# A change to a kernel

A Trainium2 kernel in raw Bass. Each change is traced through the code before it is run; then its result is given, and at the end why.

## The inputs

From the reference program:

~~~python
kernel_name = 'mk_seq_preln_d2_jaxref_r4_2d83eb'
~~~

The reference program's inputs, by name, type and shape:

~~~text
L0_attn_x: float32 [2, 1024, 512]
L0_attn_Wq: float32 [16, 512, 32]
L0_attn_bq: float32 [16, 32]
L0_attn_Wk: float32 [16, 512, 32]
L0_attn_bk: float32 [16, 32]
L0_attn_Wv: float32 [16, 512, 32]
L0_attn_bv: float32 [16, 32]
L0_attn_Wo: float32 [512, 512]
L0_attn_bo: float32 [512]
L0_ffn_gate_w: float32 [32, 512]
L0_ffn_w_gate_proj: float32 [32, 192, 512]
L0_ffn_w_up_proj: float32 [32, 192, 512]
L0_ffn_w_down_proj: float32 [32, 512, 192]
L1_attn_w_in: float32 [2048, 512]
L1_attn_w_param: float32 [2064, 512]
L1_attn_w_out: float32 [512, 1024]
L1_ffn_lut: float32 [16]
L1_ffn_gate_idx: int32 [1376, 512]
L1_ffn_up_idx: int32 [1376, 512]
L1_ffn_down_idx: int32 [512, 1376]
~~~

## The kernel

This version passes the check below. Parts that the changes do not touch are left out, as marked.

~~~python
import concourse.bass as bass
from concourse import mybir
from contextlib import ExitStack
F32 = mybir.dt.float32
I32 = mybir.dt.int32
ALU = mybir.AluOpType
ACT = mybir.ActivationFunctionType
AX = mybir.AxisListType
P = 128
N_TOK = 2048
D = 512
KD = D // P
TILES = N_TOK // P
# ... lines 14 to 21 left out
HEADS = 16
DH = D // HEADS
BATCH = 2
T = N_TOK // BATCH
TB = T // P
SCALE = DH ** -0.5
# ... lines 28 to 35 left out
    def sem(name):
        taken.append(nc.alloc_semaphore(name))
        return taken[-1]
# ... lines 39 to 65 left out
def layernorm_transposed(nc, name, x_res, x_hi, x_lo, ident, weights, x_loaded=None, rows_out=None, addends=None):
    Q = 4
    QT = TILES // Q
    width = max(src.free_size() for src, _, _ in weights)
    assert len(weights) <= TILES
    with ExitStack() as ctx:
        sb = lambda n, s: ctx.enter_context(nc.sbuf_tensor(f"{name}_{n}", s, F32))
        XB = 4 if rows_out is not None else 2
        stats, mv, xn = sb("stats", [P, TILES, 6]), sb("mv", [P, TILES, 2]), sb("xn", [P, XB, D])
        second = sb("second", [P, TILES, D]) if addends is not None else None
        var_eps, std, rstd = sb("var_eps", [P, TILES]), sb("std", [P, TILES]), sb("rstd", [P, TILES])
        stage = [sb(f"stage{b}", [P, width]) for b in range(2)]
        ps = [ctx.enter_context(nc.psum_tensor(f"{name}_tps{b}", [P, KD, P], F32)) for b in range(2)]
        sem = semaphores(ctx, nc)
# ... lines 80 to 89 left out
        def staged(n):
# ... lines 91 to 116 left out
        def _(dve):
# ... lines 118 to 132 left out
            def low_part(i):
                dve.wait_ge(hi_done, i + 1)
                toks = slice(i * P, (i + 1) * P)
# ... lines 136 to 183 left out
def attention(nc, x_res, x_loaded, ident, w, b_qk, b_v, wo, bo, w_raw, w_split):
    qk = {n: nc.dram_tensor(f"{n}_parts", (HEADS, 2, DH, N_TOK), F32).ap() for n in "qk"}
    with ExitStack() as ctx:
        inv_sums = nc.dram_tensor("inv_sums", (HEADS, N_TOK), F32).ap()
        v_rows = ctx.enter_context(nc.sbuf_tensor("v_rows", [P, TILES, D], F32))
        yT = nc.dram_tensor("yT", (HEADS, DH, N_TOK), F32).ap()
        all_sums = nc.dram_tensor("prob_sums", (HEADS, N_TOK), F32).ap()
        wo_hi = ctx.enter_context(nc.sbuf_tensor("wo_hi", [P, KD, D], F32R))
        wo_lo = ctx.enter_context(nc.sbuf_tensor("wo_lo", [P, KD, D], F32R))
        with ExitStack() as inner:
            x_hi = inner.enter_context(nc.sbuf_tensor("a_x_hi", [P, KD, N_TOK], F32R))
            x_lo = inner.enter_context(nc.sbuf_tensor("a_x_lo", [P, KD, N_TOK], F32R))
            w_hi = inner.enter_context(nc.sbuf_tensor("w_qkv_hi", [P, KD, 3 * D], F32R))
            w_lo = inner.enter_context(nc.sbuf_tensor("w_qkv_lo", [P, KD, 3 * D], F32R))
# ... lines 198 to 204 left out
def project_qkv(nc, x_hi, x_lo, w_hi, w_lo, b_qk, b_v, qk, v_rows):
    MT = 2 * D // P
    HT = P // DH
    BUFS = 4
    with ExitStack() as ctx:
        sb = lambda n, s, dt=F32: ctx.enter_context(nc.sbuf_tensor(n, s, dt))
        bias, bias_v = sb("b_qk_sb", [P, MT]), sb("b_v_sb", [P, D])
        hi, lo = sb("qk_hi", [P, 2, GROUP], F32R), sb("qk_lo", [P, 2, GROUP], F32R)
        ps = [ctx.enter_context(nc.psum_tensor(f"qk_ps{i}", [P, GROUP], F32)) for i in range(BUFS)]
        ps_v = [ctx.enter_context(nc.psum_tensor(f"v_ps{i}", [P, D], F32)) for i in range(2)]
        sem = nc.alloc_semaphore
# ... lines 216 to 220 left out
        def _(pe):
            with pe.Fori(0, GROUPS) as g:
                for m in range(MT):
                    pe.wait_ge(lo_done, g * MT + m + 1)
                    toks = bass.ds(g * GROUP, GROUP)
# ... lines 226 to 239 left out
        def _(act):
# ... lines 241 to 243 left out
            with act.Fori(0, GROUPS) as g:
                for m in range(MT):
                    act.wait_ge(product, g * MT + m + 1)
                    act.wait_ge(stored[m % 2], (g * (MT // 2) + m // 2 + 1) * 32)
                    nc.scalar.activation(hi[:, m % 2, :], ps[m % BUFS][:, :], ACT.Identity, bias=bias[:, m:m + 1]).then_inc(hi_done, 1)
        @block.vector
        def _(dve):
            dve.sem_inc(lo_done, BUFS)
            with dve.Fori(0, GROUPS) as g:
                for m in range(MT):
                    dve.wait_ge(hi_done, g * MT + m + 1)
                    nc.vector.scalar_tensor_tensor(lo[:, m % 2, :], ps[m % BUFS][:, :], bias[:, m:m + 1],
                                                   hi[:, m % 2, :].bitcast(F32), ALU.add, ALU.subtract).then_inc(lo_done, 1)
            for i in range(TILES):
                dve.wait_ge(v_product, i + 1)
                nc.vector.tensor_tensor(v_rows[:, i, :], ps_v[i % 2][:, :], bias_v[:, :], ALU.add).then_inc(v_added, 1)
        @block.sync
        def _(sp):
            sp.dma_start(bias[:, :], b_qk).then_inc(bias_loaded, 16)
            sp.dma_start(bias_v[:, :], b_v.partition_broadcast(P)).then_inc(bias_loaded, 16)
            with sp.Fori(0, GROUPS) as g:
                for m in range(MT):
                    h0 = (m % (MT // 2)) * HT
                    dst = qk["qk"[m // (MT // 2)]]
                    sp.wait_ge(lo_done, g * MT + m + 1 + BUFS)
                    for part, buf in ((0, hi), (1, lo)):
                        sp.dma_start(dst[h0:h0 + HT, part, :, bass.ds(g * GROUP, GROUP)],
                                     buf[:, m % 2, :].bitcast(F32)).then_inc(stored[m % 2], 16)
# ... lines 272 to 492 stand in the diff
                        maxima(*after(it, e))
                    evacuate(it, e)
            maxima(0, 0)
            with dve.Fori(0, BODIES - 1) as it:
                body(it, False)
            body(BODIES - 1, True)
def output_projection(nc, x_res, yT, all_sums, inv_sums, wo_hi, wo_lo, bo):
    SUB = GROUP // P
    with ExitStack() as ctx:
        sb = lambda n, s, dt=F32: ctx.enter_context(nc.sbuf_tensor(n, s, dt))
# ... lines 503 to 505 left out
        bo_all, sums = sb("bo_all", [P, D]), sb("o_sums", [P, HEADS * N_TOK // P])
        HT = P // DH
        ps_o = [ctx.enter_context(nc.psum_tensor(f"o_ps_o{b}", [P, D], F32)) for b in range(SUB)]
        sem = nc.alloc_semaphore
# ... lines 510 to 515 left out
        def _(sp):
            rows = sums.shape[1]
            toks = lambda g: slice(g * GROUP, (g + 1) * GROUP)
            def load_y(g):
                for h in range(HT):
                    sp.dma_start(y[g % 2][h * DH:(h + 1) * DH, :, :], yT[h::HT, :, toks(g)].rearrange("k d t -> d k t")).then_inc(loaded[g % 2], 16)
            def load_inv(g):
                for h in range(HT):
                    sp.dma_start(inv[g % 2][h * DH:(h + 1) * DH, :, :], inv_sums[h::HT, toks(g)].partition_broadcast(DH)).then_inc(loaded[g % 2], 16)
            sp.dma_start(sums[:, :], all_sums.rearrange("h (a t) -> (h a) t", t=rows)).then_inc(sums_loaded, 16)
# ... lines 526 to 529 left out
            sp.dma_start(inv_sums.rearrange("h (a t) -> (h a) t", t=rows), sums[:, :]).then_inc(inv_stored, 16)
# ... lines 531 to 538 left out
        def _(pool):
            pool.wait_ge(bo_loaded, 16)
            with pool.Fori(0, TILES) as i:
                nc.gpsimd.tensor_tensor(x_res[:, bass.ds(i, 1), :], x_res[:, bass.ds(i, 1), :], bo_all[:, :], ALU.add).then_inc(bo_added, 1)
# ... lines 543 to 579 left out
EXPERTS = 32
TOP_K = 8
INTER_E = 192
REST_E = INTER_E - P
W_GU = KD * 2 * INTER_E
REST_W = D
W_RAW = W_GU + D + REST_W
HALF_W = W_GU + D
W_EXPERT = 2 * HALF_W + REST_W
# ... lines 589 to 592 left out
RING = 6
PADDED = N_TOK + P
BLOCK_COLS = 2
assert BLOCKS >= N_TOK * TOP_K // SLOTS + EXPERTS - 1 and BLOCKS <= BLOCK_COLS * P
def mixture_of_experts(nc, x_res, ident, gate_wT, w_split):
# ... lines 598 to 601 left out
    with ExitStack() as ctx:
        sb = lambda n, s, dt=F32: ctx.enter_context(nc.sbuf_tensor(n, s, dt))
        block_meta, token_of = sb("block_meta_sb", [1, 3 * BLOCK_COLS * P], I32), sb("token_of", [P, BLOCKS], I32)
        with ExitStack() as inner:
            sb_i = lambda n, s, dt=F32: inner.enter_context(nc.sbuf_tensor(n, s, dt))
            routing, chosen = sb_i("routing", [P, TILES, EXPERTS]), sb_i("chosen", [P, TILES, EXPERTS])
            zeros = sb_i("m_zeros", [P, PADDED])
# ... lines 609 to 618 left out
def route(nc, x_res, x_hi, x_lo, gw_hi, gw_lo, routing, chosen, ident, zeros, acc, x_rows, acc_ready, pads_ready):
    TAKEN = -3.0e38
    with ExitStack() as ctx:
        sb = lambda n, s: ctx.enter_context(nc.sbuf_tensor(n, s, F32))
        logits, shifted, weight = sb("logits", [P, TILES, EXPERTS]), sb("shifted", [P, TILES, EXPERTS]), sb("weight", [P, TILES, EXPERTS])
        rest = sb("rest", [P, TILES, EXPERTS])
# ... lines 625 to 627 left out
        ps = ctx.enter_context(nc.psum_tensor("ps_logits", [P, TILES, EXPERTS], F32))
        sem = nc.alloc_semaphore
        product, copied, turned, exp_done, step = sem("logits_done"), sem("logits_copied"), sem("logits_turned"), sem("r_exp_done"), sem("route_step")
# ... lines 631 to 684 left out
def dispatch(nc, routing, chosen, x_rows, meta, block_meta, token_of, pads_ready):
    E, C, RT, B = EXPERTS, BLOCK_COLS, 8, 3
    with ExitStack() as ctx:
        sb = lambda n, s, dt=F32: ctx.enter_context(nc.sbuf_tensor("d_" + n, s, dt))
        chosen_bf, before, ones = sb("chosen_bf", [P, TILES, E], BF16), sb("before", [P, P], BF16), sb("ones", [P, P], BF16)
        token_i, block_i, fill_i, turn_i = sb("token_i", [P, TILES], I32), sb("block_i", [P, C], I32), sb("fill_i", [P, PER_EXPERT], I32), sb("turn_i", [P, RT], I32)
        token, block_no, fill, turn_at, one = sb("token", [P, TILES]), sb("block_no", [P, C]), sb("fill", [P, PER_EXPERT]), sb("turn_at", [P, RT]), sb("one", [P, E])
# ... lines 692 to 706 left out
        sem = lambda n: new_sem("d_" + n)
# ... lines 708 to 752 left out
        def _(pe):
# ... lines 754 to 759 left out
            for i in range(TILES - 1):
                after = TILES - 1 - i
# ... lines 762 to 774 left out
        def _(dve):
# ... lines 776 to 816 left out
            nc.vector.reduce_sum(expert[:, :], past[:, :, :], AX.X).then_inc(planned, 1)
# ... lines 818 to 820 left out
            nc.vector.reduce_sum(order[:, :], past_used[:, :, :E - 1], AX.X).then_inc(planned, 1)
            nc.vector.reduce_sum(order_prev[:, :], prev_used[:, :, :E - 1], AX.X).then_inc(planned, 1)
# ... lines 823 to 826 left out
            nc.vector.reduce_sum(turns[:, :], turned_past[:, :, :], AX.X).then_inc(planned, 1)
# ... lines 828 to 830 left out
            nc.vector.scalar_tensor_tensor(meta_i[:, 1, :], turns[:, :], -float(RING), order[:, :], ALU.mult, ALU.add).then_inc(planned, 1)
            dve.wait_ge(planned, 20)
            nc.vector.tensor_scalar_mul(meta_i[:, 1, :], meta_i[:, 1, :], float(W_EXPERT)).then_inc(plan_ready, 1)
# ... lines 834 to 845 left out
            nc.vector.tensor_scalar(empty[:, :], ps_token[:, :], 0.0, pad_row[:, :], ALU.is_equal, ALU.mult).then_inc(pads_marked, 1)
            dve.wait_ge(pads_marked, 1)
            nc.vector.scalar_tensor_tensor(token_of[:, :], ps_token[:, :], -1.0, empty[:, :], ALU.add, ALU.add)
def experts(nc, ident, x_rows, acc, block_meta, token_of, w_split, acc_ready):
    U = 8
    TURNS = 4
    X_TURNS = 8
# ... lines 853 to 859 stand in the diff
        sb = lambda n, s, dt=F32: ctx.enter_context(nc.sbuf_tensor("m_" + n, s, dt))
        ring = sb("ring", [P, RING * W_EXPERT], F32R)
        xg = [sb(f"xg{b}", [P, ROW_W]) for b in range(X_TURNS)]
        x_hi, x_lo = [sb(f"xT_hi{b}", [P, KD, P], F32R) for b in range(2)], [sb(f"xT_lo{b}", [P, KD, P], F32R) for b in range(2)]
        silu, h = [sb(f"silu{b}", [P, INTER_E]) for b in range(2)], [sb(f"h{b}", [P, 2 * P]) for b in range(2)]
        h_hi, h_lo = [sb(f"hT_hi{b}", [P, 2, P], F32R) for b in range(2)], [sb(f"hT_lo{b}", [P, 2, P], F32R) for b in range(2)]
        y = [sb(f"y{b}", [P, D]) for b in range(TURNS)]
        pb = lambda n, s: [ctx.enter_context(nc.psum_tensor(f"m_ps_{n}{b}", s, F32)) for b in range(2)]
        ps_x, ps_u, ps_h, ps_y = pb("x", [P, KD, P]), pb("u", [P, 512]), pb("h", [P, 2, 2 * P]), pb("y", [P, D])
        sem = lambda n: nc.alloc_semaphore("m_" + n)
        w_loaded = [sem(f"w_loaded{b}") for b in range(U)]
        x_loaded, scattered = [sem(f"x_loaded{b}") for b in range(X_TURNS)], [sem(f"scattered{b}") for b in range(TURNS)]
        x_turned, x_hi_done, x_lo_done, up_done, silu_done, h_done, h_turned, h_hi_done, h_lo_done, down_done, y_done = [
            sem(n) for n in ("x_turned", "x_hi_done", "x_lo_done", "up_done", "silu_done", "h_done", "h_turned", "h_hi_done", "h_lo_done", "down_done",
                             "y_done")]
        block = ctx.enter_context(nc.Block())
        exists = lambda j: not isinstance(j, int) or 0 <= j < BLOCKS
        later = lambda j: not isinstance(j, int) or j > 0
        at = lambda it, b, d, n=TURNS: (it * U + b + d, (b + d) % n, it * (U // n) + (b + d) // n)
        @block.sync
        def _(sp):
            def load(it, b):
                j = it * U + b
                sp.wait_ge(down_done, j + 1)
                expert = sp.value_load(block_meta[0:1, bass.ds(j + EXPERT_AT, 1)], min_val=0, max_val=EXPERTS - 1)
                place = sp.value_load(block_meta[0:1, bass.ds(j + RING_AT, 1)], min_val=0, max_val=(RING - 1) * W_EXPERT)
                new = sp.value_load(block_meta[0:1, bass.ds(j + NEW_AT, 1)], min_val=0, max_val=1)
                sp.dma_start(ring[:, bass.ds(place, W_EXPERT)].bitcast(F32), w_split[bass.ds(expert, 1), :, :].rearrange("e p c -> p (e c)"),
                             cond=new, bounds_check="skip_entire_dma").then_inc(w_loaded[b], 16)
# ... lines 889 to 892 left out
        def _(pool):
            LAG = 6
# ... lines 895 to 900 left out
            def scatter(j):
                pool.wait_ge(y_done, j + 1)
# ... lines 903 to 1048 left out
DHEAD = 64
S_HEADS = 16
D_INNER = S_HEADS * DHEAD
M_TILES = S_HEADS + S_HEADS // 2 + D_INNER // P
CHUNK_TOK = P // S_HEADS
CHUNKS = N_TOK // CHUNK_TOK
SEQ_TOK = N_TOK // 2 // S_HEADS
STEPS = SEQ_TOK // CHUNK_TOK
SEQS = 4
S_TOK = SEQS * SEQ_TOK
S_GROUPS = N_TOK // S_TOK
def state_space(nc, x_res, ident, expert_sums, w_proj, w_dt, w_out, lut, idx, w_ffn):
    proj = nc.dram_tensor("proj", (M_TILES, P, N_TOK), F32).ap()
    z_dram = nc.dram_tensor("z_dt", (S_HEADS, N_TOK), F32).ap()
    cs_dram = nc.dram_tensor("log_decay", (CHUNKS, P), F32).ap()
# ... lines 1064 to 1067 left out
        mask = ctx.enter_context(nc.sbuf_tensor("scan_mask", [P, P], F32))
# ... lines 1069 to 1081 left out
        ps = [ctx.enter_context(nc.psum_tensor(f"ps_z{g}", [P, GROUP], F32)) for g in range(GROUPS)]
        sem = nc.alloc_semaphore
# ... lines 1084 to 1104 left out
def project_tiles(nc, x_hi, x_lo, w_proj, proj, ident, z_dram, cs_dram, csT, decay, a_chunk, mask, lut, idx, w_ffn):
    H = CHUNKS // P
    with ExitStack() as ctx:
        sb = lambda n, s, dt=F32: ctx.enter_context(nc.sbuf_tensor(n, s, dt))
        raw = [sb(f"s_raw{b}", [P, KD, P]) for b in range(2)]
        w_hi, w_lo = [sb(f"s_w_hi{b}", [P, KD, P], F32R) for b in range(2)], [sb(f"s_w_lo{b}", [P, KD, P], F32R) for b in range(2)]
        out = [sb(f"s_out{b}", [P, N_TOK]) for b in range(2)]
        ps = [ctx.enter_context(nc.psum_tensor(f"s_ps{g}", [P, GROUP], F32)) for g in range(GROUPS)]
# ... lines 1113 to 1116 left out
        sem = nc.alloc_semaphore
# ... lines 1118 to 1123 left out
        z, neg_abs, e, l, pos, la, cs, ones, cs_p = [sb("ld_" + n, [P, H, P]) for n in ("z", "neg_abs", "e", "l", "pos", "la", "cs", "ones", "cs_p")]
        order_int, order, order_col = sb("order_int", [P, P], I32), sb("order", [P, P]), sb("order_col", [P, 1])
        z_loaded, step, act_step, turned, cs_stored, numbered = [
            sem(n) for n in ("z_loaded", "decay_step", "decay_act_step", "decay_turned", "cs_stored", "positions_numbered")]
        ps_t, ps_l, ps_n = ps[0], ps[1], ps[2]
# ... lines 1129 to 1131 left out
            def load(m, b):
                sp.dma_start(raw[b][:, :, :], w_proj[bass.ds(m, 1), :, :].rearrange("m (k p) c -> p (m k) c", p=P)).then_inc(loaded[b], 16)
            def store(m, b):
                sp.dma_start(proj[bass.ds(m, 1), :, :].rearrange("m p t -> p (m t)"), out[b][:, :]).then_inc(stored[b], 16)
            def load_idx(m, b):
                sp.dma_start(idx_st[b][:, :], idx[bass.ds(m, 1), :, :].rearrange("c p j -> p (c j)")).then_inc(idx_loaded[b], 16)
            def body(it, final):
                for b in range(2):
                    m = it * 2 + b
                    if not final:
                        sp.wait_ge(lo_done, m + 1)
                        load(m + 2, b)
                    sp.wait_ge(out_done, (m + 2) * GROUPS)
                    sp.sem_inc(stores_begun, 1)
                    store(m, b)
                    sp.wait_ge(looked_up, m + 1)
                    sp.sem_inc(stores_begun, 1)
                    sp.dma_start(w_ffn[bass.ds(m, 1), :, :].rearrange("c p j -> p (c j)"), entry[0][b][:, :].bitcast(F32)).then_inc(w_stored[b], 16)
                    if not final:
                        load_idx(m + 2, b)
# ... lines 1152 to 1289 left out
    PAIRS = S_HEADS // 2
    with ExitStack() as ctx:
        sb = lambda n, s: ctx.enter_context(nc.sbuf_tensor(n, s, F32))
# ... lines 1293 to 1305 left out
        pb = lambda n: ctx.enter_context(nc.psum_tensor(n, [P, 512], F32))
        ps_sc, ps_bx, ps_o = [[pb(f"s_ps_{c}{b}") for b in range(2)] for c in ("sc", "bx", "o")]
        ps_st, ps_y = pb("s_ps_st"), pb("s_ps_y")
        sem = nc.alloc_semaphore
        w_loaded, cs_loaded = sem("s_w_loaded"), sem("cs_loaded")
        loads_begun, turns_begun = sem("s_loads_begun"), sem("s_turns_begun")
        bx_loaded, bx_ready = sem("bx_loaded"), sem("bx_ready")
        c_loaded, gate_loaded = [[sem(f"{n}_loaded{b}") for b in range(2)] for n in ("c", "gate")]
        bx_done, sc_done, expo_done, exp_done, cdec_exp, cdec_done, silu_done = [
            sem(n) for n in ("bx_done", "sc_done", "expo_done", "s_exp_done", "cdec_exp", "cdec_done", "gate_silu_done")]
        x_out, b_out, att_done, st_done, dec_done, state_done, y_done, gated_done, o_done, o_added = [
            sem(n) for n in ("x_out", "b_out", "att_done", "st_done", "dec_done", "state_done", "y_mm_done", "gated_done", "o_done", "o_added_s")]
# ... lines 1318 to 1362 left out
            def body(it, final):
                decay_c(it, 0)
                lay_out(it, 1)
                decay_c(it, 1)
                if not final:
                    lay_out(it + 1, 0)
# ... lines 1369 to 1430 left out
            def body(it, first):
                for b in range(2):
                    prepare(it, b, 0)
                    for k in range(STEPS):
                        if k + 1 < STEPS:
                            prepare(it, b, k + 1)
                            new_states(it, b, k)
                        if not (first and b == 0):
                            project_out(*last_group(it, b), k)
                        outputs(it, b, k)
# ... lines 1441 to 1525 left out
            def body(it, first):
                for b in range(2):
                    g = it * 2 + b
                    weigh(it, b, 0)
                    for k in range(STEPS):
                        if k + 1 < STEPS:
                            weigh(it, b, k + 1)
                            update_state(it, b, k)
                        gate_outputs(it, b, k)
                        if (k + 1) % (STEPS // TT) == 0 and not (first and b == 0):
                            add_out(*last_group(it, b), k // (STEPS // TT))
# ... lines 1537 to 1544 left out
    BODIES = (JT - 1) // 2
# ... lines 1546 to 1553 left out
        sb = lambda n, s, dt=F32: ctx.enter_context(nc.sbuf_tensor(n, s, dt))
        x_hi, x_lo = sb("f_x_hi", [P, KD, N_TOK], F32R), sb("f_x_lo", [P, KD, N_TOK], F32R)
        raw = [sb(f"f_raw{b}", [P, PARTS, 512]) for b in range(2)]
# ... lines 1557 to 1560 left out
        first = [(m[:, :, :P], by_k(w_hi[0][:, part, :]), by_k(w_lo[0][:, part, :])) for part, m in ((0, gate), (1, up))]
# ... lines 1562 to 1565 left out
        sem = nc.alloc_semaphore
# ... lines 1567 to 1574 left out
            def load(j, b, rows):
                sp.wait_ge(w_lo_done, j + 1)
                for part, w in ((0, gate), (1, up)):
                    dst = raw[b][:, part, :].rearrange("p (k i) -> p k i", i=P)[:, :, :rows]
                    sp.dma_start(dst, w[:, :, bass.ds(j * P, rows)]).then_inc(loaded[b], 16)
                sp.dma_start(raw[b][:rows, 2, :], down[bass.ds(j * P, rows), :]).then_inc(loaded[b], 16)
# ... lines 1581 to 1609 left out
            def body(it, final):
                runs = runs_of(final)
                for r in range(runs):
                    if r + 1 < runs:
                        up_product(it, r + 1)
                    elif not final:
                        up_product(it + 1, 0)
                    down_product(it, r)
# ... lines 1618 to 1633 left out
            def body(it, final):
                rows = rows_of(it)
                for r in range(runs_of(final)):
                    n, r2 = it * RUNS + r, r % 2
                    act.wait_ge(up_done, n + 1)
                    nc.scalar.activation(silu[r2][:rows, :], ps_g[r2][:rows, :], ACT.Silu).then_inc(silu_done, 1)
                    act.wait_ge(h_done, n + 3)
                    act.wait_ge(down_done, n + 1)
                    nc.scalar.copy(h_hi[r2][:rows, :], h[r2][:rows, :]).then_inc(hi_done, 1)
                    if r % GROUPS < PARTS and not final:
                        split_next(split_hi, it, r)
# ... lines 1645 to 1665 left out
            def body(it, final):
                rows = rows_of(it)
                runs = runs_of(final)
                for r in range(runs):
                    n, r2 = it * RUNS + r, r % 2
                    if r > 0:
                        add_run(it, r - 1)
                    dve.wait_ge(silu_done, n + 1)
                    nc.vector.tensor_tensor(h[r2][:rows, :], ps_u[r2][:rows, :], silu[r2][:rows, :], ALU.mult).then_inc(h_done, 1)
                    dve.wait_ge(hi_done, n + 1)
                    nc.vector.tensor_tensor(h_lo[r2][:rows, :], h[r2][:rows, :], h_hi[r2][:rows, :].bitcast(F32), ALU.subtract).then_inc(lo_done, 1)
                    if r % GROUPS < PARTS and not final:
                        split_next(split_lo, it, r)
                add_run(it, runs - 1)
# ... lines 1680 to 1686 left out
        ident = ctx.enter_context(nc.sbuf_tensor("ident", [P, P], F32))
        w_ffn = nc.dram_tensor("w_ffn", (LOOKUPS, P, LOOKUP), F32).ap()
        x_loaded = load_tokens(nc, t["x"], x_res, ident)
        w_split = nc.dram_tensor("w_split", (EXPERTS, P, W_EXPERT), F32).ap()
# ... lines 1691 to 1709 left out
    rows = down.transpose(0, 2, 1)
# ... lines 1711 to 1739 left out
~~~

## The check

Each version is built for the chip and then run in the instruction-level simulator with its race detector on. The run must end, and the outputs must be finite and agree with the reference within bounds. A version can fail by a data race, a semaphore race, a deadlock, NaN or inf, wrong values, a read of memory that it has not written, or a refusal by the build. The simulator fills memory that was never written with NaN and refuses most reads of bytes that still belong to an earlier tile.

## Change 1, to the kernel above

~~~diff
--- before.py
+++ after.py
@@ -272,221 +272,279 @@
             for b in range(2):
                 sp.wait_ge(stored[b], 32 * (GROUPS * MT // 2 + 1))
 def attend(nc, qk, v_rows, yT, all_sums, w_raw, w_split):
-    PAIRS = BATCH * HEADS
-    E = 4
-    BODIES = PAIRS // E
-    CHUNKS_C = [(sb, max(sb * P, t0), t0 + 512 - max(sb * P, t0)) for sb in range(TB) for t0 in range(0, T, 512) if sb * P < t0 + 512]
-    NCH = len(CHUNKS_C)
-    RING = 4
-    LAG = 2
+    E = 2
+    BODIES = HEADS // E
+    CHUNKS = [(s, max(s * P, t0), t0 + 512 - max(s * P, t0)) for s in range(TB) for t0 in range(0, T, 512) if s * P < t0 + 512]
+    ROWS = [(tb, c, min(512, (tb + 1) * P - c)) for tb in reversed(range(TB)) for c in range(0, (tb + 1) * P, 512)]
+    NCH = len(CHUNKS)
+    PER_UNIT = BATCH * NCH
+    RING = 3
+    VW = 64
     K_QK = 3 * DH
-    CONSTS = 13 + E
-    assert NCH % RING == 0
+    CONSTS = 11 + BATCH * E + BATCH
+    GU, DN = W_GU, W_RAW - W_GU
+    assert len(ROWS) == NCH and NCH % RING == 0 and EXPERTS == 2 * HEADS
     with ExitStack() as ctx:
         sb = lambda n, s, dt=F32: ctx.enter_context(nc.sbuf_tensor(n, s, dt))
-        q_st, k_st = [sb(f"q_st{b}", [P, T], F32R) for b in range(E)], [sb(f"k_st{b}", [P, T], F32R) for b in range(E)]
-        v_pair = [sb(f"v_pair{b}", [P, TB, DH + 1]) for b in range(2)]
-        probs = [sb(f"probs{b}", [P, 512]) for b in range(RING)]
-        y_st = [sb(f"y_st{b}", [DH + 1, T]) for b in range(2)]
-        neg_max = sb("neg_max", [P, TB])
-        max_cols = sb("max_cols", [P, TB, P], F32R)
-        ident, ident_r, ones, zeros = sb("att_ident", [P, P]), sb("ident_r", [P, P], F32R), sb("ones", [P, T]), sb("zeros", [P, TB, P])
+        q_st, k_st = [sb(f"q_st{b}", [P, T], F32R) for b in range(BATCH * E)], [sb(f"k_st{b}", [P, T], F32R) for b in range(BATCH * E)]
+        v_pair = [sb(f"v_pair{b}", [P, TILES, VW]) for b in range(E)]
+        probs = [[sb(f"probs{a}{b}", [P, 512]) for b in range(RING)] for a in range(BATCH)]
+        y_st = [sb(f"y_st{b}", [P, T]) for b in range(E)]
+        neg_max, second = [sb(f"neg_max{a}", [P, TB]) for a in range(BATCH)], [sb(f"second_max{a}", [P, TB // 2]) for a in range(BATCH)]
+        max_cols = [sb(f"max_cols{a}", [P, TB, P], F32R) for a in range(BATCH)]
+        ident, ident_r = sb("att_ident", [P, P]), sb("ident_r", [P, P], F32R)
         ident_bf, mask, mask_T = sb("ident_bf", [P, P], BF16), sb("causal_mask", [P, P], BF16), sb("causal_mask_T", [P, P], BF16)
-        raw, parts = [sb(f"e_raw{b}", [P, W_RAW]) for b in range(2)], [sb(f"e_parts{b}", [P, W_EXPERT], F32R) for b in range(2)]
-        ps_r = [ctx.enter_context(nc.psum_tensor(f"ps_r{b}", [P, T], F32)) for b in range(2)]
-        ps_c = [ctx.enter_context(nc.psum_tensor(f"ps_c{b}", [P, 512], F32)) for b in range(2)]
-        ps_y = ctx.enter_context(nc.psum_tensor("ps_y", [P, T], F32))
+        raw = [[sb(f"e_raw{half}{b}", [P, w]) for b in range(2)] for half, w in ((0, GU), (1, DN))]
+        parts = [sb("e_parts0", [P, 2 * GU], F32R), sb("e_parts1", [P, 3 * D], F32R)]
+        pb = lambda n, w: ctx.enter_context(nc.psum_tensor(n, [P, w], F32))
+        ps_r, ps_c = [pb(f"ps_r{b}", 512) for b in range(2)], [pb(f"ps_c{a}", 512) for a in range(BATCH)]
+        ps_t, ps_y = pb("ps_turned", T), pb("ps_y", T)
         sem = semaphores(ctx, nc)
-        staged, y_stored = [sem(f"staged{b}") for b in range(E)], [sem(f"y_stored{b}") for b in range(2)]
-        consts, rows_done, max_done, parts_done, turned, shift_ready, cols_done, exp_done, v_ready, pv_done, y_done, turns_begun, loads_begun = [
-            sem(n) for n in ("att_consts", "rows_done", "max_done", "max_parts_done", "max_turned", "shift_ready", "cols_done", "exp_done", "v_ready",
+        staged, y_stored = [sem(f"staged{b}") for b in range(BATCH * E)], [sem(f"y_stored{b}") for b in range(E)]
+        consts, rows_done, max_done, joined, parts_done, turned, shift_ready, cols_done, exp_done, v_ready, pv_done, y_done, turns_begun, loads_begun = [
+            sem(n) for n in ("att_consts", "rows_done", "max_done", "max_joined", "max_parts_done", "max_turned", "shift_ready", "cols_done", "exp_done", "v_ready",
                              "pv_done", "y_done", "v_turns_begun", "q_loads_begun")]
-        raw_loaded, split_stored = [sem(f"e_raw_loaded{b}") for b in range(2)], [sem(f"e_split_stored{b}") for b in range(2)]
-        split_hi, split_lo = sem("e_split_hi"), sem("e_split_lo")
+        raw_loaded = [[sem(f"e_raw_loaded{half}{b}") for b in range(2)] for half in range(2)]
+        split_done, split_stored = [sem(f"e_split_done{half}") for half in range(2)], [sem(f"e_split_stored{half}") for half in range(2)]
+        split_hi = sem("e_split_hi")
         block = ctx.enter_context(nc.Block())
-        head = lambda it, e: it * (E // 2) + e // 2
+        unit = lambda it, e: it * E + e
         after = lambda it, e: (it, e + 1) if e + 1 < E else (it + 1, 0)
+        first_unit = lambda it, e: isinstance(it, int) and it == 0 and e == 0
         @block.gpsimd
         def _(pool):
-            for t, value in ((mask, 0.0), (mask_T, 0.0), (ident, 0.0), (ones, 1.0)):
+            for t, value in ((mask, 0.0), (mask_T, 0.0), (ident, 0.0), (y_st[0], 1.0), (y_st[1], 0.0)):
                 pool.memset(t[:, :], value).then_inc(consts, 1)
-            pool.memset(zeros[:, :, :], 0.0).then_inc(consts, 1)
-            for b in range(2):
-                pool.memset(v_pair[b][:, :, DH:], 1.0).then_inc(consts, 1)
-            pool.wait_ge(consts, 7)
+            for b in range(E):
+                pool.memset(v_pair[b][:, :, :], 0.0).then_inc(consts, 1)
+            pool.wait_ge(consts, 5 + E)
+            for b in range(E):
+                pool.memset(v_pair[b][:, :, DH:DH + 1], 1.0).then_inc(consts, 1)
             pool.affine_select(out=mask[:, :], in_=mask[:, :], compare_op=ALU.is_ge, fill=NEG,
                                base=0, pattern=[[-1, P]], channel_multiplier=1).then_inc(consts, 1)
             pool.affine_select(out=mask_T[:, :], in_=mask_T[:, :], compare_op=ALU.is_ge, fill=NEG,
                                base=0, pattern=[[1, P]], channel_multiplier=-1).then_inc(consts, 1)
             pool.affine_select(out=ident[:, :], in_=ident[:, :], compare_op=ALU.not_equal, fill=1.0,
                                base=0, pattern=[[-1, P]], channel_multiplier=1).then_inc(consts, 1)
-            HALVES = W_RAW - REST_W
-            def load_raw(p, b):
-                pool.dma_start(raw[b][:, :], w_raw[bass.ds(p, 1), :, :].rearrange("e p c -> p (e c)")).then_inc(raw_loaded[b], 16)
+            pool.wait_ge(consts, CONSTS)
             def take_v(it, e):
-                pool.wait_ge(pv_done, (it * E + e + 1) * NCH)
+                u = unit(it, e)
+                if not (isinstance(it, int) and it == 0):
+                    pool.wait_ge(pv_done, (u - 1) * PER_UNIT + BATCH * RING)
+                    pool.sem_inc(turns_begun, 1)
+                nc.gpsimd.tensor_copy(v_pair[e][:, :, :DH], v_rows[:, :, bass.ds(u * DH, DH)]).then_inc(v_ready, 1)
+            def split_gate_up(it, e, x):
+                p = unit(it, e) * 2 + x
+                pool.wait_ge(raw_loaded[0][x], unit(it, e) * 16 + 16)
                 pool.sem_inc(turns_begun, 1)
-                nc.gpsimd.tensor_copy(v_pair[e % 2][:, :, :DH],
-                                      v_rows[:, e % 2 * TB:(e % 2 + 1) * TB, bass.ds(head(it, e) * DH, DH)]).then_inc(v_ready, 1)
-            def split_expert(it, e, first, final):
-                p, b = it * E + e, e % 2
-                pool.wait_ge(raw_loaded[b], (it * (E // 2) + e // 2 + 1) * 16)
+                pool.wait_ge(split_stored[0], p * 16 + 16)
                 pool.sem_inc(turns_begun, 1)
-                if not (first and e < 2):
-                    pool.wait_ge(split_stored[b], (it * (E // 2) + e // 2) * 16)
-                    pool.sem_inc(turns_begun, 1)
-                rest = parts[b][:, 2 * HALVES:]
-                nc.gpsimd.tensor_copy(parts[b][:, :HALVES], raw[b][:, :HALVES]).then_inc(split_hi, 1)
-                nc.gpsimd.tensor_copy(rest, raw[b][:, HALVES:]).then_inc(split_hi, 1)
-                pool.wait_ge(split_hi, p * 2 + 2)
+                nc.gpsimd.tensor_copy(parts[0][:, :GU], raw[0][x][:, :]).then_inc(split_hi, 1)
+                pool.wait_ge(split_hi, p * 4 + 1)
                 pool.sem_inc(turns_begun, 1)
-                nc.gpsimd.tensor_tensor(parts[b][:, HALVES:2 * HALVES], raw[b][:, :HALVES], parts[b][:, :HALVES].bitcast(F32), ALU.subtract).then_inc(split_lo, 1)
-                pool.wait_ge(split_lo, p * 2 + 1)
+                nc.gpsimd.tensor_tensor(parts[0][:, GU:], raw[0][x][:, :], parts[0][:, :GU].bitcast(F32), ALU.subtract).then_inc(split_done[0], 1)
+            def split_down(it, e, x):
+                p = unit(it, e) * 2 + x
+                rest = parts[1][:, 2 * D:]
+                pool.wait_ge(raw_loaded[1][x], unit(it, e) * 16 + 16)
                 pool.sem_inc(turns_begun, 1)
-                nc.gpsimd.tensor_tensor(rest[REST_E:, :], raw[b][REST_E:, HALVES:], rest[REST_E:, :].bitcast(F32), ALU.subtract).then_inc(split_lo, 1)
-                pool.wait_ge(split_lo, p * 2 + 2)
+                pool.wait_ge(split_stored[1], p * 16 + 16)
                 pool.sem_inc(turns_begun, 1)
-                pool.dma_start(w_split[bass.ds(p, 1), :, :].rearrange("e p c -> p (e c)"), parts[b][:, :].bitcast(F32)).then_inc(split_stored[b], 16)
-                if not (final and e >= E - 2):
-                    load_raw(p + 2, b)
-            def body(it, first, final):
+                nc.gpsimd.tensor_copy(rest, raw[1][x][:, D:]).then_inc(split_hi, 1)
+                nc.gpsimd.tensor_copy(parts[1][:, :D], raw[1][x][:, :D]).then_inc(split_hi, 1)
+                pool.wait_ge(split_hi, p * 4 + 3)
+                pool.sem_inc(turns_begun, 1)
+                nc.gpsimd.tensor_tensor(parts[1][:, D:2 * D], raw[1][x][:, :D], parts[1][:, :D].bitcast(F32), ALU.subtract).then_inc(split_hi, 1)
+                pool.wait_ge(split_hi, p * 4 + 4)
+                pool.sem_inc(turns_begun, 1)
+                nc.gpsimd.tensor_tensor(rest[REST_E:, :], raw[1][x][REST_E:, D:], rest[REST_E:, :].bitcast(F32), ALU.subtract).then_inc(split_done[1], 1)
+            def body(it):
                 for e in range(E):
                     take_v(it, e)
-                    split_expert(it, e, first, final)
-            for b in range(2):
-                load_raw(b, b)
-            body(0, True, False)
-            with pool.Fori(1, BODIES - 1) as it:
-                body(it, False, False)
-            body(BODIES - 1, False, True)
-            for b in range(2):
-                pool.wait_ge(split_stored[b], 16 * (PAIRS // 2))
+                    for x in range(2):
+                        split_gate_up(it, e, x)
+                        split_down(it, e, x)
+            for half in range(2):
+                pool.sem_inc(split_stored[half], 16)
+            body(0)
+            with pool.Fori(1, BODIES) as it:
+                body(it)
         @block.sync
         def _(sp):
-            sp.sem_inc(y_stored[0], 32)
-            sp.sem_inc(y_stored[1], 32)
+            for b in range(E):
+                sp.sem_inc(y_stored[b], 64)
             def load(it, e):
-                sp.wait_ge(cols_done, (it * E + e + 1) * NCH)
+                u = unit(it, e)
+                for a in range(BATCH):
+                    toks = slice(a * T, (a + 1) * T)
+                    part = lambda n, i, j: qk[n][bass.ds(u, 1), i:j, :, toks].rearrange("h a d t -> (h a d) t")
+                    for rows, n, part0, part1 in ((0, "q", 0, 2), (2, "q", 0, 1), (0, "k", 0, 1), (1, "k", 0, 2)):
+                        dst = (q_st if n == "q" else k_st)[e * BATCH + a][rows * DH:(rows + part1 - part0) * DH, :]
+                        sp.dma_start(dst.bitcast(F32), part(n, part0, part1)).then_inc(staged[e * BATCH + a], 16)
+            def load_raw(it, e, x, half):
+                cols = slice(0, GU) if half == 0 else slice(GU, W_RAW)
+                sp.dma_start(raw[half][x][:, :], w_raw[bass.ds(unit(it, e) * 2 + x, 1), :, cols].rearrange("e p c -> p (e c)")).then_inc(raw_loaded[half][x], 16)
+            def store_split(it, e, x, half):
+                p = unit(it, e) * 2 + x
+                sp.wait_ge(split_done[half], p + 1)
                 sp.sem_inc(loads_begun, 1)
-                toks = slice(e % 2 * T, (e % 2 + 1) * T)
-                parts = lambda n, a, b: qk[n][bass.ds(head(it, e), 1), a:b, :, toks].rearrange("h a d t -> (h a d) t")
-                for rows, n, part0, part1 in ((0, "q", 0, 2), (2, "q", 0, 1), (0, "k", 0, 1), (1, "k", 0, 2)):
-                    dst = (q_st if n == "q" else k_st)[e][rows * DH:(rows + part1 - part0) * DH, :]
-                    sp.dma_start(dst.bitcast(F32), parts(n, part0, part1)).then_inc(staged[e], 16)
+                cols = slice(0, 2 * GU) if half == 0 else slice(2 * GU, W_EXPERT)
+                sp.dma_start(w_split[bass.ds(p, 1), :, cols].rearrange("e p c -> p (e c)"), parts[half][:, :].bitcast(F32)).then_inc(split_stored[half], 16)
             def store(it, e):
-                sp.wait_ge(y_done, it * E + e + 2)
+                u = unit(it, e)
+                sp.wait_ge(y_done, u + 2)
                 sp.sem_inc(loads_begun, 1)
-                toks = slice(e % 2 * T, (e % 2 + 1) * T)
-                sp.dma_start(yT[bass.ds(head(it, e), 1), :, toks].rearrange("h d t -> (h d) t"), y_st[e % 2][:DH, :]).then_inc(y_stored[e % 2], 16)
-                sp.dma_start(all_sums[bass.ds(head(it, e), 1), toks], y_st[e % 2][DH:, :]).then_inc(y_stored[e % 2], 16)
+                for a in range(BATCH):
+                    toks = slice(a * T, (a + 1) * T)
+                    sp.dma_start(yT[bass.ds(u, 1), :, toks].rearrange("h d t -> (h d) t"), y_st[e][a * VW:a * VW + DH, :]).then_inc(y_stored[e], 16)
+                    sp.dma_start(all_sums[bass.ds(u, 1), toks], y_st[e][a * VW + DH:a * VW + DH + 1, :]).then_inc(y_stored[e], 16)
+            def body(it, final):
+                for e in range(E):
+                    for x in range(2):
+                        for half in range(2):
+                            store_split(it, e, x, half)
+                            if not (final and e == E - 1):
+                                load_raw(*after(it, e), x, half)
+                    if not final:
+                        sp.wait_ge(cols_done, (unit(it, e) + 1) * PER_UNIT)
+                        sp.sem_inc(loads_begun, 1)
+                        load(it + 1, e)
+                    store(it, e)
             for e in range(E):
                 load(0, e)
+            for x in range(2):
+                for half in range(2):
+                    load_raw(0, 0, x, half)
             with sp.Fori(0, BODIES - 1) as it:
-                for e in range(E):
-                    store(it, e)
-                    load(it + 1, e)
-            for e in range(E):
-                store(BODIES - 1, e)
-            for b in range(2):
-                sp.wait_ge(y_stored[b], 32 * (PAIRS // 2 + 1))
+                body(it, False)
+            body(BODIES - 1, True)
+            for b in range(E):
+                sp.wait_ge(y_stored[b], 64 * (BODIES + 1))
+            for half in range(2):
+                sp.wait_ge(split_stored[half], 16 * (EXPERTS + 1))
         @block.tensor
         def _(pe):
-            pe.sem_inc(cols_done, E * NCH)
-            pe.sem_inc(pv_done, 2 * NCH)
-            def rows(it, e, i):
-                p, tb = it * E + e, TB - 1 - i
-                if i == 0:
-                    pe.wait_ge(staged[e], (it + 1) * 64)
-                    if not (isinstance(it, int) and it == 0 and e == 0):
-                        pe.wait_ge(shift_ready, p)
-                pe.wait_ge(max_done, p * TB + i + 1)
-                ps, width = ps_r[i % 2], (tb + 1) * P
-                for c in range(0, width, 512):
-                    n_c = min(512, width - c)
-                    nc.tensor.matmul(ps[:, c:c + n_c], q_st[e][:K_QK, tb * P:(tb + 1) * P], k_st[e][:K_QK, c:c + n_c], start=True, stop=(c + n_c < width))
-                nc.tensor.matmul(ps[:, tb * P:width], ident_bf[:, :], mask[:, :], start=False, stop=True).then_inc(rows_done, 1)
-            def turn_maxima(it, e):
-                pe.wait_ge(parts_done, (it * E + e + 1) * 2)
+            pe.sem_inc(pv_done, BATCH * RING)
+            def rows(it, e, n):
+                a, (tb, c, w) = n // NCH, ROWS[n % NCH]
+                q, k, ps = q_st[e * BATCH + a], k_st[e * BATCH + a], ps_r[n % 2]
+                if n % NCH == 0:
+                    pe.wait_ge(staged[e * BATCH + a], (it + 1) * 64)
+                pe.wait_ge(max_done, unit(it, e) * PER_UNIT + n + 1)
+                diagonal = c + w == (tb + 1) * P
+                last = nc.tensor.matmul(ps[:, :w], q[:K_QK, tb * P:(tb + 1) * P], k[:K_QK, c:c + w], start=True, stop=not diagonal)
+                if diagonal:
+                    last = nc.tensor.matmul(ps[:, w - P:w], ident_bf[:, :], mask[:, :], start=False, stop=True)
+                last.then_inc(rows_done, 1)
+            def turn_maxima(it, e, a):
+                p = unit(it, e) * BATCH + a
+                pe.wait_ge(parts_done, (p + 1) * 2)
+                if not (first_unit(it, e) and a == 0):
+                    pe.wait_ge(shift_ready, p)
                 for tb in range(TB):
-                    last = nc.tensor.matmul(ps_r[0][:, tb * P:(tb + 1) * P], max_cols[:, tb, :], ident_r[:, :], start=True, stop=True)
+                    last = nc.tensor.matmul(ps_t[:, tb * P:(tb + 1) * P], max_cols[a][:, tb, :], ident_r[:, :], start=True, stop=True)
                 last.then_inc(turned, 1)
-            def columns(it, e, j):
-                s, t0, width = CHUNKS_C[j]
+            def columns(it, e, a, j):
+                s, t0, width = CHUNKS[j]
+                q, k = q_st[e * BATCH + a], k_st[e * BATCH + a]
                 if j == 0:
-                    pe.wait_ge(shift_ready, it * E + e + 1)
-                pe.wait_ge(exp_done, (it * E + e) * NCH + j + 1)
+                    pe.wait_ge(shift_ready, unit(it, e) * BATCH + a + 1)
+                pe.wait_ge(exp_done, unit(it, e) * PER_UNIT + j * BATCH + a + 1)
                 diagonal = t0 == s * P
-                last = nc.tensor.matmul(ps_c[j % 2][:, :width], k_st[e][:, s * P:(s + 1) * P], q_st[e][:, t0:t0 + width], start=True, stop=not diagonal)
+                last = nc.tensor.matmul(ps_c[a][:, :width], k[:, s * P:(s + 1) * P], q[:, t0:t0 + width], start=True, stop=not diagonal)
                 if diagonal:
-                    last = nc.tensor.matmul(ps_c[j % 2][:, :P], ident_bf[:, :], mask_T[:, :], start=False, stop=True)
+                    last = nc.tensor.matmul(ps_c[a][:, :P], ident_bf[:, :], mask_T[:, :], start=False, stop=True)
                 last.then_inc(cols_done, 1)
-            def output(it, e, j):
-                p = it * E + e
-                s, t0, width = CHUNKS_C[j]
-                if j == 0:
-                    pe.wait_ge(v_ready, p + 1)
-                    pe.wait_ge(y_done, p + 1)
-                pe.wait_ge(exp_done, p * NCH + j + 3)
-                nc.tensor.matmul(ps_y[:DH + 1, t0:t0 + width], v_pair[e % 2][:, s, :], probs[j % RING][:, :width],
+            def output(it, e, a, j):
+                u = unit(it, e)
+                s, t0, width = CHUNKS[j]
+                if j == 0 and a == 0:
+                    pe.wait_ge(v_ready, u + 1)
+                    pe.wait_ge(y_done, u + 1)
+                pe.wait_ge(exp_done, u * PER_UNIT + j * BATCH + a + 1 + BATCH)
+                nc.tensor.matmul(ps_y[a * VW:(a + 1) * VW, t0:t0 + width], v_pair[e][:, a * TB + s, :], probs[a][j % RING][:, :width],
                                  start=(s == 0), stop=(t0 + width == (s + 1) * P)).then_inc(pv_done, 1)
             def body(it, final):
                 for e in range(E):
                     more = not (final and e == E - 1)
                     for j in range(NCH):
-                        columns(it, e, j)
-                        if more and j < TB:
-                            rows(*after(it, e), j)
-                        if more and j == NCH - 1:
-                            turn_maxima(*after(it, e))
-                        if j >= LAG:
-                            output(it, e, j - LAG)
-                    for j in range(NCH - LAG, NCH):
-                        output(it, e, j)
+                        for a in range(BATCH):
+                            columns(it, e, a, j)
+                        if more and 1 <= j <= 8:
+                            for n in range((j - 1) * 3, j * 3):
+                                rows(*after(it, e), n)
+                        if j >= 2 and j % 2 == 0:
+                            for i in (j - 2, j - 1):
+                                for a in range(BATCH):
+                                    output(it, e, a, i)
+                        if more and j in (7, 10):
+                            turn_maxima(*after(it, e), 0 if j == 7 else 1)
+                    for i in (NCH - 2, NCH - 1):
+                        for a in range(BATCH):
+                            output(it, e, a, i)
             pe.wait_ge(consts, CONSTS)
-            for i in range(TB):
-                rows(0, 0, i)
-            turn_maxima(0, 0)
+            for a in range(BATCH):
+                for n in range(a * NCH, (a + 1) * NCH):
+                    rows(0, 0, n)
+            for a in range(BATCH):
+                turn_maxima(0, 0, a)
             with pe.Fori(0, BODIES - 1) as it:
                 body(it, False)
             body(BODIES - 1, True)
         @block.scalar
         def _(act):
-            act.sem_inc(exp_done, 2)
+            act.sem_inc(exp_done, BATCH)
             with act.Fori(0, BODIES) as it:
                 for e in range(E):
-                    p = it * E + e
-                    for j, (_, _, width) in enumerate(CHUNKS_C):
-                        act.wait_ge(pv_done, p * NCH + j - RING + 1 + 2 * NCH)
-                        act.wait_ge(cols_done, (p + E) * NCH + j + 1)
-                        nc.scalar.activation(probs[j % RING][:, :width], ps_c[j % 2][:, :width], ACT.Exp, scale=SCALE).then_inc(exp_done, 1)
+                    for j, (_, _, width) in enumerate(CHUNKS):
+                        for a in range(BATCH):
+                            n = unit(it, e) * PER_UNIT + j * BATCH + a
+                            act.wait_ge(pv_done, n + 1)
+                            act.wait_ge(cols_done, n + 1)
+                            nc.scalar.activation(probs[a][j % RING][:, :width], ps_c[a][:, :width], ACT.Exp, scale=SCALE).then_inc(exp_done, 1)
         @block.vector
         def _(dve):
-            dve.wait_ge(consts, 10)
+            dve.wait_ge(consts, 8 + 2 * E)
             nc.vector.tensor_copy(ident_bf[:, :], ident[:, :]).then_inc(consts, 1)
             nc.vector.tensor_copy(ident_r[:, :], ident[:, :]).then_inc(consts, 1)
-            nc.vector.tensor_copy(max_cols[:, :, :], zeros[:, :, :]).then_inc(consts, 1)
-            for b in range(E):
-                nc.vector.tensor_copy(k_st[b][K_QK:, :], ones[K_QK:, :]).then_inc(consts, 1)
+            for a in range(BATCH):
+                nc.vector.tensor_copy(max_cols[a][:, :, :], y_st[1][:, :].rearrange("p (b t) -> p b t", t=P)).then_inc(consts, 1)
+            for b in range(BATCH * E):
+                nc.vector.tensor_copy(k_st[b][K_QK:, :], y_st[0][K_QK:, :]).then_inc(consts, 1)
             dve.wait_ge(consts, CONSTS)
             dve.sem_inc(max_done, 2)
             dve.sem_inc(y_done, 1)
+            def maximum(it, e, n):
+                a, (tb, c, w) = n // NCH, ROWS[n % NCH]
+                dst = neg_max[a][:, tb:tb + 1] if c == 0 else second[a][:, tb - TB // 2:tb - TB // 2 + 1]
+                dve.wait_ge(rows_done, unit(it, e) * PER_UNIT + n + 1)
+                nc.vector.tensor_reduce(dst, ps_r[n % 2][:, :w], AX.X, ALU.max, negate=True).then_inc(max_done, 1)
+            def join(it, e, a):
+                p = unit(it, e) * BATCH + a
+                dve.wait_ge(max_done, (p + 1) * NCH + 2)
+                far = neg_max[a][:, TB // 2:]
+                nc.vector.tensor_tensor(far, far, second[a][:, :], ALU.min).then_inc(joined, 1)
+                dve.wait_ge(joined, p + 1)
+                nc.vector.tensor_copy(max_cols[a][:, :, K_QK], neg_max[a][:, :]).then_inc(parts_done, 1)
+                dve.wait_ge(parts_done, p * 2 + 1)
+                nc.vector.tensor_tensor(max_cols[a][:, :, K_QK + 1], neg_max[a][:, :], max_cols[a][:, :, K_QK].bitcast(F32), ALU.subtract).then_inc(parts_done, 1)
+            def shift(it, e, a):
+                dve.wait_ge(turned, unit(it, e) * BATCH + a + 1)
+                nc.vector.tensor_copy(q_st[e * BATCH + a][K_QK:, :], ps_t[K_QK:, :]).then_inc(shift_ready, 1)
             def maxima(it, e):
-                p = it * E + e
-                for i in range(TB):
-                    tb = TB - 1 - i
-                    dve.wait_ge(rows_done, p * TB + i + 1)
-                    nc.vector.tensor_reduce(neg_max[:, tb:tb + 1], ps_r[i % 2][:, :(tb + 1) * P], AX.X, ALU.max, negate=True).then_inc(max_done, 1)
-                dve.wait_ge(max_done, p * TB + TB + 2)
-                nc.vector.tensor_copy(max_cols[:, :, K_QK], neg_max[:, :]).then_inc(parts_done, 1)
-                dve.wait_ge(parts_done, p * 2 + 1)
-                nc.vector.tensor_tensor(max_cols[:, :, K_QK + 1], neg_max[:, :], max_cols[:, :, K_QK].bitcast(F32), ALU.subtract).then_inc(parts_done, 1)
-                dve.wait_ge(turned, p + 1)
-                nc.vector.tensor_copy(q_st[e][K_QK:, :], ps_r[0][K_QK:, :]).then_inc(shift_ready, 1)
+                for n in range(NCH):
+                    maximum(it, e, n)
+                join(it, e, 0)
+                for n in range(NCH, PER_UNIT):
+                    maximum(it, e, n)
+                join(it, e, 1)
+                for a in range(BATCH):
+                    shift(it, e, a)
             def evacuate(it, e):
-                p = it * E + e
-                dve.wait_ge(pv_done, (p + 3) * NCH)
-                dve.wait_ge(y_stored[e % 2], (it * (E // 2) + e // 2 + 1) * 32)
-                nc.vector.tensor_copy(y_st[e % 2][:, :], ps_y[:DH + 1, :]).then_inc(y_done, 1)
+                u = unit(it, e)
+                dve.wait_ge(pv_done, (u + 1) * PER_UNIT + BATCH * RING)
+                dve.wait_ge(y_stored[e], (it + 1) * 64)
+                nc.vector.tensor_copy(y_st[e][:, :], ps_y[:, :]).then_inc(y_done, 1)
             def body(it, final):
                 for e in range(E):
                     if not (final and e == E - 1):
@@ -853,7 +911,7 @@
     BODIES = BLOCKS // U
     NB = BLOCK_COLS * P
     EXPERT_AT, RING_AT, NEW_AT = 0, NB, 2 * NB
-    GU_HI, DN_HI, GU_LO, DN_LO, DN_REST = 0, W_GU, HALF_W, HALF_W + W_GU, 2 * HALF_W
+    GU_HI, GU_LO, DN_HI, DN_LO, DN_REST = 0, W_GU, 2 * W_GU, 2 * W_GU + D, 2 * HALF_W
     W_UP = 2 * INTER_E
     assert BLOCKS % U == 0
     with ExitStack() as ctx:
~~~

### Trace

1. Hunks.
- Hunk 1, `attend`: one unit is now a head with both batches. E=2, BODIES=8, NCH=12, PER_UNIT=24, RING=3, CONSTS=17. New buffers: `second`, `probs[a][b]`, split `raw`/`parts`, PSUM `ps_t`. `ones` and `zeros` are replaced by `y_st[0]` and `y_st[1]`. Raw loads and split stores move to SP. New semaphores: `joined`, `split_done`.
- Hunk 2, `experts`: offsets become GU_HI, GU_LO, DN_HI, DN_LO, DN_REST.

2. PSUM banks: `ps_r` 2, `ps_c` 2, `ps_t` 2, `ps_y` 2, total 8. SBUF per partition in KiB: q and k 32, `v_pair` 8, `probs` 12, `y_st` 8, `max_cols` 8, `raw` 2×6+2×4=20, `parts` 12+6=18. With `v_rows` 32 and `wo` 16 this is about 156, plus 32 if `x_res` is [P, TILES, D]; under 208.

3. `consts`. Pool gives 5+2 memsets and waits for 7, so the column-DH memset follows the zero fill. Then 2 memsets and 3 selects bring it to 12 = `8 + 2 * E`. DVE adds 2+2+4=8, total 20. CONSTS = 11+4+2 = 17 disagrees. In the old code the total was 10+3+4 = 17 = 13+E, the full count. Now `wait_ge(consts, 17)` passes after five DVE copies: `ident_bf`, `ident_r`, `max_cols[0]`, `max_cols[1]`, `k_st[0]`. The ones-rows copies into `k_st[1..3][K_QK:]` are not covered by it.

4. Do later waits cover those three copies? `rows` reads only `k[:K_QK]`, and the loads write rows 0..95. `columns` reads all 128 rows of k, after `shift_ready`, which a later DVE `tensor_copy` increments on completion. The Trainium skill, "PSUM — Partial Sum Buffer", states that the VectorE queue is strict FIFO and that engine-attached increments fire on completion; it does not say in that place that an earlier DVE write is then complete. For `k_st[1]` the chain has no wait on increment 18. DVE itself waits only for 17, then, among the semaphores it raises itself, on `max_done`, `joined`, `parts_done`, all from later instructions. The reader is PE, many DVE instructions later. Order holds only if DVE completions are in program order. The same holds for the read of `y_st[0]` by those copies against the write in `evacuate(0,0)` on DVE. This is a possible race. The value 17 itself has one source: all 12 Pool increments precede any DVE one, and 17 is the fifth DVE increment.

5. `split_hi` counts. Per expert: 1 in gate-up, 3 in down, so 4 per p. The waits p*4+1, +3, +4 match. At p=0 the wait for 3 needs both copies. The last subtract reads `rest`, covered by 3. `split_done[1]` follows the wait for 4, so the store sees all writes complete except its own producer's, which it waits for.

6. `split_stored`: seeded 16, with the wait p*16+16. p=0 passes; p=1 needs store 0; p=31 needs 512. The final value is 16×33 = 528, as waited. One store is in flight per semaphore. `load_raw` into `raw[half][x]` follows the wait `split_done[half] >= p+1`, after the readers. `raw_loaded` needs 16(u+1): the prologue gives 16, and each unit one more.

7. Layout: `parts[0]` fills 0..3072 and `parts[1]` fills 3072..4608 = W_EXPERT. GU_LO=1536, DN_HI=3072, DN_LO=3584, DN_REST=2×2048=4096. These match. The uses of the offsets are left out.

8. `take_v`: for u=2 the wait is `pv_done >= 24+6`, all outputs of unit 0, the last reader of `v_pair[0]`. For u=15 it is 14×24+6, unit 13 done. Closed. ACT's `pv_done >= n+1` with seed 6 needs output n−6, the same a at j−3, which is the same ring slot. Outputs are issued in n order. The exp for j=3 needs output j=0, issued at j=2; j=4 needs output 1, issued at j=2; j=5 needs output 2, issued at j=4. `columns(j)` needs exp(j−1), so no cycle arises.

9. `rows` and `ps_r`: `max_done >= u*24+n+1` with seed 2 needs the reduce n−2, same bank. ROWS has 2 chunks for tb 7..4 and 1 for tb 3..0, total 12. `second` indices are tb−4, range 0..3, all written. With negate, `min` of the two halves is the negated maximum. `join` waits (p+1)*12+2. Overwrite of `neg_max[a]` by the next unit follows `turned` waits in `shift`, hence `parts_done`.

10. PE/DVE cycle? Rows 0..11 are issued by j=4, 12..23 by j=8. At j=7 PE issues rows 18..20, which need reduce 18; DVE has done `join(0)` before reduce 12, so `turn_maxima(a=0)` finds `parts_done`. Its `shift_ready >= p` came in the previous unit. At j=10, turn a=1 needs `join(1)`, then `shift_ready >= p`, which is shift a=0 after `join(1)`, needing only turn 0. Progress holds, and `ps_t` is guarded. `join` rewriting `max_cols[a]` follows DVE's wait on the previous `turned`.

11. `shift` writes `q_st[K_QK:]` of unit u+1, last read by the columns of u−1. `turned` comes from later matmuls, and the Trainium skill, "TensorE: Matmul & The Clock Gate", states that matmuls end in program order. Closed. `load(it+1,e)` waits `cols_done >= (u+1)*24` without a seed, all columns of u; the rows of u came earlier. `staged` needs 64(it+1).

12. SP cycle? In the body for u, SP waits on the splits of u, which need `take_v(u)`, which needs unit u−2. It then waits on the columns of u and `y_done >= u+2`. DVE runs `maxima(u+1)` before `evacuate(u)`; load(u+1) was issued in the body for u−1. `evacuate(u)` needs the store of u−2. No cycle. The final `y_stored` is 64×9.

13. `ps_y`: a=0 writes partitions 0..63, a=1 writes 64..127. `start=(s == 0)` occurs at j=0 and j=1, in separate banks. The Trainium skill, "PSUM — Partial Sum Buffer", says the bits clear per bank and written quadrant, so the groups are independent, and column tiles may share a bank. All 128 partitions and 1024 columns are written before `evacuate`. `y_done >= u+1` guards reuse. The operands are F32 with output starts 0 and 64. The sums come from partitions 32 and 96.

14. Seed of `split_stored`: Pool increments it after `consts`; the SP DMA follows `split_done`, so it is ordered. Pool's two adjacent waits are separated by `sem_inc`.

15. Weighing. The one disagreement is CONSTS=17 against 20 increments. It leaves three DVE copies uncovered by a direct wait: their writes to `k_st[1..3]` against the PE reads, and their reads of `y_st[0]` against `evacuate`. Later DVE increments cover them only by same-engine completion order. No wait on any engine names increments 18 to 20, where the earlier version waited for the full count. The forecast is a data race, first met at `columns(0,0,1,0)` reading `k_st[1][96:]`; a pass follows if in-order completion on DVE is credited.

Verdict before the run: it fails with a data race (chance of passing: 42 in 100).

### Result

The version failed with a data race.

~~~text
RaceCondition: Serialization hazard (Pool instruction with Q7 core 0 reading SBUF partitions 64-79 then Pool instruction with Q7 core 4 reading SBUF partitions 64-79): the earlier instruction is Pool instruction #43 and engine Pool is only synchronized with Pool instructions through #42 when the current instruction issues; two Q7 cores both reading, or both writing, the same 16 SBUF partitions at the same time can corrupt data and hang the Pool engine (seen on trn2 hardware). Make the Pool engine wait for the earlier instruction's completion before it issues the current one.
Earlier instruction:
I-1080 :  PL TensorTensor out=[dt.float32r@e_parts1_set+99328:[[1536, 64], [1, 512]]] in=[dt.float32@e_raw10_set+66048:[[1024, 64], [1, 512]], dt.float32@e_parts1_set+99328:[[1536, 64], [1, 512]]] op=AluOpType.subtract  update:S[e_split_done1]++1
Current instruction:
I-1085 :  PL TensorCopy out=[dt.float32r@e_parts0_set:[[3072, 128], [1, 1536]]] in=[dt.float32@e_raw01_set:[[1536, 128], [1, 1536]]]  update:S[e_split_hi]++1
~~~

## Trying a fix

The message names Pool instruction #43, the subtract of `split_down` on `rest[REST_E:, :]`: 64 partitions from 64, so the core count starts there and Q7 core 0 reads 64-79. The current one is the 128-partition copy of `raw[0][1]` into `parts[0]`, whose core 4 reads 64-79. Pool is synchronized only through #42, the subtract behind `split_hi` `p*4+4`. #43 increments `split_done[1]`, for which only SP waits; `raw_loaded` and `split_stored[0]` do not order #43. The change dropped Pool's last `split_lo` wait, which stood before its store. Pool must wait for #43 before any next instruction: `split_gate_up`, or, after x=1, the next unit's `take_v`, which has the same gap. A wait at the end of `split_down` covers both.

~~~diff
--- before.py
+++ after.py
@@ -359,4 +359,6 @@
                 pool.sem_inc(turns_begun, 1)
                 nc.gpsimd.tensor_tensor(rest[REST_E:, :], raw[1][x][REST_E:, D:], rest[REST_E:, :].bitcast(F32), ALU.subtract).then_inc(split_done[1], 1)
+                pool.wait_ge(split_done[1], p + 1)
+                pool.sem_inc(turns_begun, 1)
             def body(it):
                 for e in range(E):
~~~

`split_done[1]` rises once per expert, so `p + 1` is reached exactly when this subtract completes, and its next increment comes after the wait. No other engine is needed, so no cycle arises. The added `sem_inc` keeps adjacent waits apart, as elsewhere, and no memory is added. The remaining risk is a hidden fault: `CONSTS` is 17 against 20 increments, though later DVE waits probably cover the last three copies. A pass is likelier. Chance of passing: 79 in 100.

The patched version passed the check.

The pass confirms that Pool's wait on `split_done[1]` cures the fault in the check; the patched version was not run on a chip. The wait covers the follow-ups in `split_gate_up` and `take_v` alike. It gives up the overlap in which idle cores could start the next Pool instruction during the 64-partition subtract, and leaves the rest of the change. The pass does not make `CONSTS` = 17 the full count of 20.

## Why change 1 failed

Two Q7 cores must not both read, or both write, the same 16 partitions at once, even in different buffers: the message states this, and cores are counted from the operand's start partition. The Trainium skill, "GPSIMD Engine Reference", adds that consecutive Pool instructions are no barrier between cores. Before the change, `pool.wait_ge(split_lo, p * 2 + 2)` protected the subtract. Whether the cores meet on a chip depends on timing.

The trace in hindsight. The forecast of a data race was right, by a wrong cause. Step 15 decided it on CONSTS=17 against 20 increments. The counts hold (12 Pool, 8 DVE), but "first met at `columns(0,0,1,0)` reading `k_st[1][96:]`" is false: the first report is on Pool. Two more clauses of step 15 are false: CONSTS was not "The one disagreement", because a Pool wait was missing too, and "a pass follows if in-order completion on DVE is credited" fails, because the Pool overlap does not depend on DVE order. The patched version keeps CONSTS=17 and passes, so the check does not report step 4's suspicion; that settles nothing for the chip. Steps 5 and 6 counted `split_hi`, `split_done` and `split_stored` correctly, but did not look at the Pool instruction after the partition-64 subtract or list the removed `split_lo` wait. Step 2 guessed the shape of `x_res`, and step 7 left the uses of the offsets open; the pass shows enough space and agreeing values.

To carry over. When a change removes or moves a Pool wait, or adds or moves a Pool instruction, look for an earlier and a later Pool compute instruction whose operands start at different partitions, so that two different cores both read, or both write, the same 16 partitions. Check that Pool waits for the completion of the earlier one before it issues the later one, whichever of the two starts at partition 0 and even when the buffers differ.
